# A change to a kernel

A Trainium2 kernel in raw Bass. Each change is traced through the code before it is run; then its result is given, and at the end why.

## The inputs

From the reference program:

~~~python
kernel_name = 'mk_gnn_preln_d4_gnn_r32_ba7d56'
~~~

The reference program's inputs, by name, type and shape:

~~~text
x: float32 [3125, 64]
src: int32 [53125]
dst: int32 [53125]
edge_attr_3: float32 [53125, 3]
edge_attr_64: float32 [53125, 64]
edge_weight: float32 [53125]
L0_gnn_W_self: float32 [64, 64]
L0_gnn_b_self: float32 [64]
L0_gnn_W_neigh: float32 [64, 64]
L0_gnn_b_neigh: float32 [64]
L1_gnn_Wd1: float32 [3, 64]
L1_gnn_bd1: float32 [64]
L1_gnn_g1: float32 [64]
L1_gnn_b1: float32 [64]
L1_gnn_Wd2: float32 [64, 64]
L1_gnn_bd2: float32 [64]
L1_gnn_g2: float32 [64]
L1_gnn_b2: float32 [64]
L1_gnn_W1: float32 [64, 64]
L1_gnn_W2: float32 [64, 64]
L1_gnn_W3: float32 [64, 64]
L2_gnn_u: float32 [16, 64]
L2_gnn_W1: float32 [128, 64]
L2_gnn_b1: float32 [64]
L2_gnn_g1: float32 [64]
L2_gnn_be1: float32 [64]
L2_gnn_W2: float32 [128, 64]
L2_gnn_b2: float32 [64]
L2_gnn_g2: float32 [64]
L2_gnn_be2: float32 [64]
~~~

## The kernel

This version passes the check below. Parts that the changes do not touch are left out, as marked.

~~~python
import numpy as np
import concourse.bass as bass
from concourse import mybir
from contextlib import ExitStack
F32 = mybir.dt.float32
BF16 = mybir.dt.bfloat16
F32R = mybir.dt.float32r
I32 = mybir.dt.int32
U8 = mybir.dt.uint8
U16 = mybir.dt.uint16
U32 = mybir.dt.uint32
ALU = mybir.AluOpType
ACT = mybir.ActivationFunctionType
AX = mybir.AxisListType.X
N, D, E = 3125, 64, 53125
CH = 512
J = CH // 128
HALF = -(-E // (2 * CH)) * CH
NCH = HALF // CH
NIT = NCH // 2
B0 = E - HALF
OVER = HALF - B0
LASTA = CH - OVER
NB = -(-N // 128)
NBP = NB + 1
NPAIR = NBP // 2
NLAST = N - (NB - 1) * 128
PARTS = {"a": slice(0, 16), "b": slice(16, NB)}
PAIRS = {"a": range(0, 8), "b": range(8, NPAIR)}
NQ = NIT // 2
NROW = 2 * NCH
NX = 3 * J
NFIRST = 4
NU = -(-NB // 4)
MULTIPLIED = {2: [c for c in range(NCH) if c % 13 in (1, 3, 6, 8, 11)], 3: [c for c in range(NCH) if c % 5 in (1, 3)]}
FETCHED = {layer: [c for c in range(NCH) if c not in some] for layer, some in MULTIPLIED.items()}
ACT_U = {2: (2, 5), 3: (1, 4)}
DVE_U = {layer: tuple(u for u in range(NU) if u not in some) for layer, some in ACT_U.items()}
NW = NBP * D
NV = NB * D
NSCRATCH = 13504
HR, HC = 125, E // 125
HSTEP = 2 * 8
HPRE = HC - NIT * HSTEP
BIG = 1e30
EPS = 1e-5
def build(nc, T, out):
    ctx = ExitStack()
    with ctx:
        def sb(name, shape, dt=F32):
            return ctx.enter_context(nc.sbuf_tensor(name, shape, dt))
        sems = {}
        def S(name, slot=None):
            key = name if slot is None else f"{name} [{slot}]"
            if key not in sems:
                sems[key] = ctx.enter_context(nc.semaphore(key.replace(" ", "_").strip("]").replace("[", "")))
            return sems[key]
# ... lines 58 to 68 left out
        def past(n, each=1):
            return (n + 1) * each
        def n_chunks(before, n, each=1):
            return past(n + before * NIT, each)
        def n_gathered(layer, n):
            return {0: 0, 1: 0, 2: NQ, 3: NQ + len(FETCHED[2]) // 4}[layer] * 128 + n * 128
        def n_same(chunks, c):
            return sum(1 for other in chunks if other <= c and other % 2 == c % 2)
        def tile(layer, m, u):
            sets = len(onehot[layer]) // NU
            return onehot[layer][m % sets * NU + u]
        def n_used(layer, m, u):
            sets = len(onehot[layer]) // NU
            return (m - sets) * NU + u + 1 if m >= sets else None
        def after(layer, m):
            some = MULTIPLIED[layer] + [NCH]
            return range(some[m] + 1, some[m + 1])
        def n_last_rows(layer, part):
            return 16 * (layer + 1) * (PARTS[part].stop - PARTS[part].start)
        def n_scan_stored(layer, n):
            return n_chunks((0, 1, None, 2)[layer], n, 16)
        def n_scanned(layer, n):
            return n_chunks(layer, n)
        def n_out_transposed(layer, n):
            return n_chunks(layer, n)
        def n_evacuated(layer, n):
            return n_chunks(layer, n)
        def n_in_transposed(layer, n):
            return n_chunks((0, 1, None, 2)[layer], n)
# ... lines 98 to 116 left out
        def stage(name):
            engine = next(e for e in stages if name in stages[e])
            return S(f"{engine} stages"), stages[engine].index(name) + 1
        def stage_of(name):
            counted.append(name)
            return stage(name)[0]
        counted = []
        def dram(name, shape):
            return nc.dram_tensor(name, shape, F32, kind="Internal").ap()
# ... lines 126 to 131 left out
        src_row = nc.dram_tensor("src_row", (2, HALF), U16, kind="Internal").ap()
        quarter_dram = nc.dram_tensor("src_quarter", (2, NCH, 3, CH), U8, kind="Internal").ap()
        keep_dram = nc.dram_tensor("keep_rows", (2, HALF), U8, kind="Internal").ap()
        def rounded_over(name, shape):
            with nc.sbuf_tensor(name, shape, F32R) as operands:
                return operands
# ... lines 138 to 143 left out
        W = sb("W", [128, 12, 128])
# ... lines 145 to 153 left out
        both = sb("both", [128, 128])
        small = sb("small", [128, 8, 32])
        rowidx = sb("rowidx", [128, NB], U32)
        node_i = sb("node_i", [128, NB], I32)
# ... lines 158 to 165 left out
        BROWS = 2 * 32 + 1
# ... lines 167 to 171 left out
        wgt = sb("wgt", [128, J, NROW])
        rowcol = sb("rowcol", [128, 2, NU])
        ea3_r = rounded_over("rounded_ea3", [128, 2 * CH])
        ea3 = sb("ea3", [128, NCH, X3])
        Gring = [sb(f"gathered{k}", [128, J * 2 * 2 * D]) for k in range(2)]
        def Gw(k, width, m=0):
            n = J * 2 * width
            return Gring[k][:, m * n:(m + 1) * n].rearrange("p (j h d) -> p j h d", h=2, d=width)
        def pair(k, m, j):
            return Gring[k][:, m * CH + j * 2 * D:m * CH + (j + 1) * 2 * D]
# ... lines 182 to 184 left out
        P = ctx.enter_context(nc.psum_tensor("psum", [128, 8, 512], F32))
        PF = P[:, :, :].rearrange("p b n -> p (b n)")
        def take(start, whole=arena):
            at = [start]
            def f(n):
                at[0] += n
                assert at[0] <= whole.shape[1]
                return whole[:, at[0] - n:at[0]]
            return f
# ... lines 194 to 223 left out
        onehot = {2: [*[kept(2 * CH) for _ in range(3)], *[spare_r[:, n * 2 * CH:(n + 1) * 2 * CH] for n in range(2)],
                      ea3_r[:, :], ostage_r[:, :]], 3: [exact(2 * CH) for _ in range(2 * NU)]}
        rowb = [spared(CH).bitcast(U16) for _ in range(2)]
        quarter = [spared(3 * CH // 4).bitcast(U8).rearrange("p (q e) -> p q e", q=3) for _ in range(2)]
        rows = [spared(CH) for _ in range(2)]
# ... lines 229 to 255 left out
        def halves_of(arr, w=1):
            return bass.AP(tensor=arr.tensor, offset=0, ap=[[B0 * w, 2], [1, HALF * w]])
        def chunk(arr, i, k, w=1):
            return halves_of(arr, w)[:, bass.ds(i * (2 * CH * w) + k * CH * w, CH * w)] \
                .rearrange("h (p x) -> p h x", x=J * w)
        def at(i, k, n=CH):
            return bass.ds(i * (2 * n) + k * n, n)
        def scan_rows(layer, i, k):
            return segs[layer].rearrange("(h e) d -> h e d", h=2)[:, bass.ds(i * (2 * CH) + k * CH, CH), :] \
                .rearrange("h (p j) d -> p h (j d)", j=J)
        def events(i, first=False):
            return 0 if first else i * 4 - 2
        def scans_stored(engine, layer):
            for k in range(4 if layer == 2 else 2):
                if layer == 2:
                    engine.wait_ge(S("L2 scan stored", k), past(NIT // 2, 16))
                else:
                    engine.wait_ge(S("scan stored", k), n_scan_stored(layer, NIT))
# ... lines 274 to 276 left out
        def _(sp):
            def load_by_row(dst, src, done, w=1):
                for hf in range(2):
                    sp.dma_start(dst[hf * NCH:(hf + 1) * NCH, :],
                                 bass.AP(tensor=src.tensor, offset=hf * B0 * w, ap=[[CH * w, NCH], [1, CH * w]])) \
                        .then_inc(S(done), 16)
# ... lines 283 to 302 left out
            def load_blocks(done, matrices):
                for sl in halves:
                    for slot, m in matrices:
                        sp.dma_start(W[sl, slot, sl], m).then_inc(S(done), 16)
# ... lines 307 to 327 left out
            def load_keep():
                for first, end, done in ((0, NFIRST * CH, "first keep loaded"), (NFIRST * CH, HALF, "keep loaded")):
                    for hf in range(2):
                        sp.dma_start(keep[halves[hf], first:end], keep_dram[hf, first:end].partition_broadcast(64)) \
                            .then_inc(S(done), 16)
            load_keep()
            def store_scan(layer, i, k):
                sp.wait_ge(S("evacuated", k), n_evacuated(layer, i + 1))
                sp.dma_start(scan_rows(layer, i, k), ostage[k][:, :, :, :].rearrange("p h j d -> p h (j d)")) \
                    .then_inc(S("scan stored", k), 16)
# ... lines 338 to 344 left out
            def tail_row(layer, w):
                scans_stored(sp, layer)
                sp.dma_start(tail[:, 0:w], segs[layer][B0 - 1, :].partition_broadcast(128)) \
                    .then_inc(S("tail loaded", layer), 16)
            def node_table(layer, made, src):
                for part, r in PARTS.items():
                    sp.wait_ge(*stage(f"{made} {part}"))
                    sp.dma_start(tab[layer].rearrange("(b p) d -> p b d", p=128)[:, r, :], src[:, r, :]) \
                        .then_inc(S("table stored", layer), 16)
            tail_row(0, D)
            node_table(1, "w3 copied", tabs)
            def load_d(i, k):
                sp.dma_start(dch[k], d_dram[:, at(i, k)]).then_inc(S("d loaded", k), 16)
# ... lines 358 to 363 left out
            def l1_store(i, k):
                sp.wait_ge(S("evacuated", k), n_evacuated(1, i + 1))
                sp.dma_start(scan_rows(1, i, k), ostage1[k].rearrange("p h j d -> p h (j d)")) \
                    .then_inc(S("scan stored", k), 16)
            def l1_body(i, first=False, more=True):
                for k in range(2):
                    if more:
                        sp.wait_ge(S("u made", k), past(i + 1))
                        load_d(i + 1, k)
                    if k == 1:
                        l1_store(i, 0)
                    elif not first:
                        l1_store(i - 1, 1)
# ... lines 377 to 385 left out
            def load_rows(layer, m):
                if m >= 2:
                    sp.wait_ge(S(f"L{layer} DVE onehots made"), (m - 1) * len(DVE_U[layer]))
                    if ACT_U[layer]:
                        sp.wait_ge(S(f"L{layer} distances made"), (m - 1) * len(ACT_U[layer]))
                c = MULTIPLIED[layer][m]
                for hf in range(2):
                    sp.dma_start(rowb[m % 2][:, hf * CH:(hf + 1) * CH],
                                 src_row[hf, c * CH:(c + 1) * CH].partition_broadcast(128)) \
                        .then_inc(S(f"L{layer} rows loaded", m % 2), 16)
            def load_quarters(layer, m):
                if m >= 2:
                    sp.wait_ge(S(f"L{layer} quarters picked", 1), m - 1)
                for hf in range(2):
                    sp.dma_start(quarter[m % 2][halves[hf], :, :],
                                 quarter_dram[hf, MULTIPLIED[layer][m]].partition_broadcast(64)) \
                        .then_inc(S(f"L{layer} quarters loaded", m % 2), 16)
            def load_ea(c):
                if c >= 2:
                    sp.wait_ge(S("ea transposed", c % 2), past((c - 2) // 2 + 1))
                for hf in range(2):
                    sp.dma_start(ea_ring[c % 2][:, :, hf, :],
                                 T["edge_attr_64"][c * CH + hf * B0:(c + 1) * CH + hf * B0, :]
                                 .rearrange("(p j) d -> p j d", j=J)).then_inc(S("ea loaded", c % 2), 16)
# ... lines 410 to 473 left out
            def gather_chunk(layer, k, i, out, done):
                for j in range(J):
                    for hf in range(2):
                        pool.indirect_dma_start(
                            out=out[:, j, hf, :], out_offset=None, in_=tab[layer],
                            in_offset=bass.IndirectOffsetOnAxis(
                                ap=idx[:, j, hf * NCH + 2 * i + k:hf * NCH + 2 * i + k + 1].bitcast(U32), axis=0)) \
                            .then_inc(done, 16)
            def first_gathers():
                for n in range(NQ):
                    for m in range(2):
                        for k in range(2):
                            i = n * 2 + m
                            if n:
                                pool.wait_ge(S("L0 msg made", k), past(i - 1))
                            gather_chunk(0, k, i, Gw(k, D, m), S("gathered", 2 * m + k))
            def wide_gathers():
                for i in range(NIT):
                    for k in range(2):
                        pool.wait_ge(S("L1 split", k), past(i))
                        gather_chunk(1, k, i, Gw(k, 2 * D), S("wide gathered", k))
# ... lines 495 to 532 left out
        def _(pe):
            def to_channels(src, made, done, part=None, b=0):
                pe.wait_ge(*stage(made))
                for q in PAIRS[part] if part else range(NPAIR):
                    last = nc.tensor.transpose(PF[:, b * 512 + q * 128:b * 512 + (q + 1) * 128],
                                               src[:, 2 * q:2 * q + 2, :].rearrange("p b d -> p (b d)"), ident[:, :])
                last.then_inc(stage_of(done), 1)
            def linear(rhs, b, done, part=None):
                for q in PAIRS[part] if part else range(NPAIR):
                    last = nc.tensor.matmul(PF[:, b * 512 + q * 128:b * 512 + (q + 1) * 128],
                                            hT[:, q * 128:(q + 1) * 128], rhs, start=True, stop=True)
                last.then_inc(stage_of(done), 1)
            def rows_transposed(rows, n, bank, done):
                for t in range(n):
                    last = nc.tensor.transpose(P[:, bank + t // 4, t % 4 * NROW:(t % 4 + 1) * NROW], rows[:, t::n],
                                               ident[0:NROW, 0:NROW])
                last.then_inc(stage_of(done), 1)
# ... lines 550 to 568 left out
            def x3_transposes(m, event=None):
                if event is not None:
                    pe.wait_ge(S("gelu made"), past(event))
                for k in range(2):
                    last = nc.tensor.transpose(P[0:X3, 4, k * 128:(k + 1) * 128],
                                               ea3[:, 2 * m + k, :], ident[:, :])
                last.then_inc(S("x3 transposed"), 1)
            def mlp1_products(m, first=False):
                pe.wait_ge(S("x3 copied"), m + 1)
                if not first:
                    pe.wait_ge(S("norms1 made"), m)
                for k in range(2):
                    last = nc.tensor.matmul(P[:, k, :], x3t[0:X3 + 1, k * 128:(k + 1) * 128],
                                            Wd1[:, :, :].rearrange("p r d -> p (r d)"), start=True, stop=True)
                last.then_inc(S("mlp1 made"), 1)
            def mlp2_products():
                for k in range(2):
                    nc.tensor.matmul(P[:, 2 + k, :], bones[0:BROWS, :], brow3[0:BROWS, :], start=True, stop=True)
                    for j in range(J):
                        last = nc.tensor.matmul(P[:, 2 + k, j * 128:(j + 1) * 128], y1[k][:, j::J], W[:, WD2, :],
                                                start=False, stop=True, skip_group_check=True)
                last.then_inc(S("mlp2 made"), 1)
            def norm_transpose(layer, k):
                for j in range(J):
                    last = nc.tensor.transpose(P[:, 4, j::J],
                                               mlp[layer][:, k * CH + j * 128:k * CH + (j + 1) * 128], ident[:, :])
                last.then_inc(S("norm transposed"), 1)
            def l0_in(i, k):
                pe.wait_ge(S("L0 msg made", k), past(i + 1))
                pe.wait_ge(S("scanned", 1 - k), n_scanned(0, i + k))
                for j in range(J):
                    last = nc.tensor.transpose(P[:, 5, j::J], msg[k][:, j * 128:(j + 1) * 128], ident[:, :])
                last.then_inc(S("in transposed", k), 1)
            def l0_out(i, k):
                pe.wait_ge(S("scanned", k), n_scanned(0, i + 1))
                pe.wait_ge(S("evacuated", 1 - k), n_evacuated(0, i + k))
                for j in range(J):
                    last = nc.tensor.transpose(P[:, 6, j * 128:(j + 1) * 128], scanb[k][:, j::J], ident[:, :])
                last.then_inc(S("out transposed", k), 1)
            def l0_hist(i):
                pe.wait_ge(S("onehots made"), i + 1)
                for t in range(HSTEP):
                    last = nc.tensor.matmul(P[:, 7, 0:NB], one_p[0:HR, t * 128:(t + 1) * 128],
                                            one_b[0:HR, t * NB:(t + 1) * NB], start=False, stop=True,
                                            skip_group_check=True)
                last.then_inc(S("hist added"), 1)
# ... lines 615 to 650 left out
            pe.wait_ge(*stage("counts copied"))
            nc.tensor.matmul(P[:, 7, 64:64 + NB], upper[:, :], small[:, 0, 0:NB], start=True, stop=True)
            nc.tensor.matmul(P[:, 7, 96:96 + NB], ones[:, :], small[:, 0, 0:NB], start=True, stop=True) \
                .then_inc(stage_of("prefix made"), 1)
            mlp2_products()
# ... lines 656 to 659 left out
            pe.wait_ge(*stage("span parts made"))
            nc.tensor.matmul(P[:, 7, 128:130], ones[:, :], small[:, 7, 0:2], start=True, stop=True) \
                .then_inc(stage_of("span parts summed"), 1)
            pe.wait_ge(*stage("rows indexed"))
# ... lines 664 to 681 left out
            def l1_out_m(i, k):
                pe.wait_ge(S("m scanned", k), past(i + 1))
                pe.wait_ge(S("m evacuated", 1 - k), past(i + k))
                for j in range(J):
                    last = nc.tensor.transpose(P[:, 2, j * 128:(j + 1) * 128], mrun[k][:, 1 + j:CH + 1:J], ident[:, :])
                last.then_inc(S("m transposed", k), 1)
            def l1_out(i, k):
                pe.wait_ge(S("scanned", k), n_scanned(1, i + 1))
                pe.wait_ge(S("evacuated", 1 - k), n_evacuated(1, i + k))
                for n, run in enumerate((srun[k], orun[k])):
                    for j in range(J):
                        last = nc.tensor.transpose(P[:, 3 + n, j * 128:(j + 1) * 128], run[:, j::J], ident[:, :])
                last.then_inc(S("out transposed", k), 1)
# ... lines 695 to 721 left out
            def multiply(layer, m, hf, bank):
# ... lines 723 to 725 left out
                for u in range(NU):
# ... lines 727 to 730 left out
                    for t in range(2):
                        b = 4 * u + 2 * t
                        for n in range(len(parts[layer]) if b < NB else 0):
                            last = nc.tensor.matmul(P[:, bank + t, :],
                                                    parts[layer][n][:, b:b + 2, :].rearrange("p b d -> p (b d)"),
                                                    tile(layer, m, u)[:, hf * CH:(hf + 1) * CH],
                                                    start=(u == 0 and n == 0), stop=(b + 4 >= NB and n == len(parts[layer]) - 1))
                    if hf == 1:
# ... lines 739 to 741 left out
            def ea_transposes(c):
                k = c % 2
                pe.wait_ge(S("ea loaded", c % 2), (c // 2 + 1) * 32)
                pe.wait_ge(S("eaT copied", k), past(c // 2))
                for j in range(J):
                    last = nc.tensor.transpose(P[:, k, j::J], ea_ring[c % 2][:, j, :, :].rearrange("p h d -> p (h d)"),
                                               ident[:, :])
                last.then_inc(S("ea transposed", k), 1)
# ... lines 750 to 774 left out
            def combine(tag):
                for n, name in enumerate(("mean", "var")):
                    pe.wait_ge(*stage(f"{tag} {name} part made"))
                    nc.tensor.matmul(P[:, 7, n:n + 1], both[:, :], bn[:, 2 + n:3 + n], start=True, stop=True) \
                        .then_inc(stage_of(f"{tag} {name} summed"), 1)
# ... lines 780 to 809 left out
            def l3_out(i, k):
                pe.wait_ge(S("scanned", k), n_scanned(3, i + 1))
                pe.wait_ge(S("evacuated", k), n_evacuated(3, i))
                for j in range(J):
                    last = nc.tensor.transpose(P[:, 6 + k, j * 128:(j + 1) * 128], scanb[k][:, j::J], ident[:, :])
                last.then_inc(S("out transposed", k), 1)
            def l3_in(c):
                g = FETCHED[3].index(c)
                pe.wait_ge(S("gathered", g % 4), n_gathered(3, g // 4 + 1))
                if g >= 2:
                    before = FETCHED[3][g - 2]
                    pe.wait_ge(S("scanned", before % 2), n_scanned(3, before // 2 + 1))
                for j in range(J):
                    last = nc.tensor.transpose(P[:, 4 + g % 2, j::J], pair(g % 2, g // 2 % 2, j), ident[:, :])
                last.then_inc(S("in transposed", g % 2), 1)
# ... lines 825 to 837 left out
        def _(act):
            def copy(dst, src, need, done, scale=1.0):
                act.wait_ge(*stage(need))
                nc.scalar.activation(dst, src, ACT.Copy, scale=scale).then_inc(stage_of(done), 1)
            def evacuate(layer, i, k, bank):
                act.wait_ge(S("out transposed", k), n_out_transposed(layer, i + 1))
                act.wait_ge(S("scan stored", k), n_scan_stored(layer, i))
                nc.scalar.activation(ostage[k][:, :, :, :].rearrange("p h j d -> p j h d"),
                                     P[:, bank, :].rearrange("p (j h d) -> p j h d", h=2, d=D), ACT.Copy) \
                    .then_inc(S("evacuated", k), 1)
# ... lines 848 to 858 left out
            def x3_copy(m):
                act.wait_ge(S("x3 transposed"), m + 1)
                nc.scalar.activation(x3t[0:X3, :], P[0:X3, 4, 0:256], ACT.Copy).then_inc(S("x3 copied"), 1)
            def squares(layer, n):
                act.wait_ge(S(f"mlp{layer + 1} made"), n + 1)
                nc.scalar.activation(square[layer], PF[:, layer * 2 * CH:(layer + 1) * 2 * CH], ACT.Square) \
                    .then_inc(S(f"squares{layer + 1} made"), 1)
            def gelu1(k, event):
                act.wait_ge(S("norm transposed"), event)
                nc.scalar.activation(y1[k], P[:, 4, :], ACT.Gelu, bias=cols[:, B1:B1 + 1],
                                     scale=cols[:, G1:G1 + 1]).then_inc(S("gelu made"), 1)
            def gelu2(slot, k, event):
                act.wait_ge(S("norm transposed"), event)
                nc.scalar.activation(dout[slot][:, k * CH:(k + 1) * CH], P[:, 4, :], ACT.Gelu, bias=cols[:, B2:B2 + 1],
                                     scale=cols[:, G2:G2 + 1]).then_inc(S("gelu made"), 1)
            def second_gelus(n, slot, event):
                act.wait_ge(S("d stored", slot), past(n, 16))
                for k in range(2):
                    gelu2(slot, k, event + k)
                act.wait_ge(S("gelu made"), past(event + 1))
                act.dma_start(d_dram[:, bass.ds((n * 2 + slot) * (2 * CH), 2 * CH)], dout[slot]) \
                    .then_inc(S("d stored", slot), 16)
# ... lines 881 to 905 left out
            def copy_channels(dst, need, done, part):
                c = slice(PAIRS[part].start * 128, PAIRS[part].stop * 128)
                copy(dst[:, c], PF[:, c], f"{need} {part}", f"{done} {part}")
            def copy_nodes(dst, bank, need, done, part, scale=1.0):
                r = PARTS[part]
                copy(dst[:, r, :], PF[:, bank * 512:bank * 512 + NV].rearrange("p (b d) -> p b d", d=D)[:, r, :],
                     f"{need} {part}", f"{done} {part}", scale=scale)
# ... lines 913 to 923 left out
            def l1_evacuate_run(i, k, n):
                return nc.scalar.activation(
                    ostage1[k][:, :, :, n * D:(n + 1) * D].rearrange("p h j d -> p j h d"),
                    P[:, 2 + n, :].rearrange("p (j h d) -> p j h d", h=2, d=D), ACT.Copy)
            def l1_evacuate_m(i, k):
                act.wait_ge(S("m transposed", k), past(i + 1))
                act.wait_ge(S("scan stored", k), n_scan_stored(1, i))
                l1_evacuate_run(i, k, 0).then_inc(S("m evacuated", k), 1)
            def l1_evacuate(i, k):
                act.wait_ge(S("out transposed", k), n_out_transposed(1, i + 1))
                for n in (1, 2):
                    last = l1_evacuate_run(i, k, n)
                last.then_inc(S("evacuated", k), 1)
            def l1_negate(i, k):
                act.wait_ge(S("m scanned", k), past(i))
                nc.scalar.activation(neg[k], keep[:, at(i, k)], ACT.Copy, scale=BIG, bias=-BIG) \
                    .then_inc(S("neg made", k), 1)
# ... lines 941 to 970 left out
            def distances_and_onehots(layer, m):
# ... lines 972 to 974 left out
                def distances(n):
                    if made + n >= len(temps):
                        act.wait_ge(S(f"L{layer} ACT onehots made"), made + n - len(temps) + 1)
                    nc.scalar.activation(temps[(made + n) % len(temps)], rowb[m % 2], ACT.Abs,
                                         bias=rowcol[:, 1, ACT_U[layer][n]:ACT_U[layer][n] + 1]).then_inc(S(f"L{layer} distances made"), 1)
                for n in range(len(temps) - 1):
                    distances(n)
                for n, u in enumerate(ACT_U[layer]):
# ... lines 983 to 985 left out
                    if n_used(layer, m, u):
                        act.wait_ge(S(f"L{layer} onehots used"), n_used(layer, m, u))
                    nc.scalar.activation(tile(layer, m, u), temps[(made + n) % len(temps)], ACT.Relu, scale=-1.0, bias=1.0) \
                        .then_inc(S(f"L{layer} ACT onehots made"), 1)
            def first_quarter(layer, m, hf, bank):
                if hf == 0:
                    act.wait_ge(S(f"L{layer} first half multiplied"), m + 1)
                else:
                    act.wait_ge(S(f"L{layer} onehots used"), (m + 1) * NU)
                nc.scalar.activation(rows[m % 2][halves[hf], :], P[0:64, bank, :], ACT.Copy) \
                    .then_inc(S(f"L{layer} first quarter copied", hf), 1)
            def copy_eaT(c):
                i, k = c // 2, c % 2
                act.wait_ge(S("ea transposed", k), past(i + 1))
                act.wait_ge(S("ea product made", k), past(i))
                nc.scalar.activation(eaT[k][:, :], P[:, k, :], ACT.Copy).then_inc(S("eaT copied", k), 1)
# ... lines 1002 to 1025 left out
            def activate(m):
                pair_m = arena[:, bass.ds(m * (2 * CH), 2 * CH)]
                nc.scalar.activation(pair_m, pair_m, ACT.Silu, bias=bn[:, 6:7], scale=bn[:, 5:6]) \
                    .then_inc(S("edges activated"), 1)
            def l2_evacuate(n, slot):
                i, k = n * 2 + slot // 2, slot % 2
                act.wait_ge(S("out transposed", k), n_out_transposed(2, i + 1))
                act.wait_ge(S("L2 scan stored", slot), past(n, 16))
                nc.scalar.activation(ostage2[slot].rearrange("p h j d -> p j h d"),
                                     P[:, k, :].rearrange("p (j h d) -> p j h d", h=2, d=D), ACT.Copy) \
                    .then_inc(S("evacuated", k), 1)
            def l2_body(n, more=True):
                for slot in range(4):
                    if more and slot % 2 == 0:
                        activate(n * 2 + 2 + slot // 2)
                    l2_evacuate(n, slot)
# ... lines 1042 to 1073 left out
        def _(dve):
            v = nc.vector
            steps = [0]
            def step(ins):
                steps[0] += 1
                ins.then_inc(S("dve step"), 1)
                dve.wait_ge(S("dve step"), steps[0])
            def bc(colmat, r=slice(0, NB)):
                return colmat[:, r].unsqueeze(2).to_broadcast([128, r.stop - r.start, D])
            def rsqrt(n, step, tuned=False):
                arg, res, t = (rs[:, m, n] for m in range(3))
                magic, first = (0x5f1ffff9, (0.703952253, 2.38924456)) if tuned else (0x5f3759df, (0.5, 3.0))
                step(v.tensor_scalar(t.bitcast(I32), arg.bitcast(I32), 1, None, ALU.arith_shift_right))
                step(v.tensor_scalar(res.bitcast(I32), t.bitcast(I32), -1.0, float(magic), ALU.mult, ALU.add))
                for c, m in (first, *[(0.5, 3.0)] * (1 if tuned else 2)):
                    step(v.scalar_tensor_tensor(t, res, -c, arg, ALU.mult, ALU.mult))
                    step(v.tensor_tensor(t, t, res, ALU.mult))
                    step(v.scalar_tensor_tensor(res, t, c * m, res, ALU.add, ALU.mult))
            def layernorm_relu(dst, done, r=slice(0, NB)):
                xs, xc, hs = x[:, r, :], tmp[:, r, :], dst[:, r, :]
                s1, s2 = small[:, 1, r], small[:, 2, r]
                step(v.reduce_sum(s1, xs, axis=AX))
                step(v.tensor_scalar(s1, s1, 1.0 / D, None, ALU.mult))
                step(v.tensor_tensor(xc, xs, bc(small[:, 1, :], r), ALU.subtract))
                step(v.tensor_tensor(hs, xc, xc, ALU.mult))
                step(v.reduce_sum(s2, hs, axis=AX))
                step(v.tensor_scalar(rs[:, 0, r], s2, 1.0 / D, EPS, ALU.mult, ALU.add))
                rsqrt(r, step)
                step(v.scalar_tensor_tensor(hs, xc, 0.0, bc(rs[:, 1, :], r), ALU.max, ALU.mult))
                dve.sem_inc(stage_of(done), 1)
            def add_to_x(bank, r=slice(0, NB)):
                step(v.tensor_tensor(x[:, r, :], x[:, r, :],
                                     PF[:, bank * 512:bank * 512 + NV].rearrange("p (b d) -> p b d", d=D)[:, r, :],
                                     ALU.add))
            step(v.memset(dst_rows[:, 0:1], -1))
            step(v.memset(x[:, NB - 1:NBP, :], 0.0))
# ... lines 1110 to 1118 left out
            dve.wait_ge(S("dst rows loaded"), 64)
            step(v.tensor_tensor(keep_rows, dst_rows[:, 1:CH + 1], dst_rows[:, 0:CH], ALU.is_equal))
            dve.wait_ge(*stage("indices transposed"))
            step(v.tensor_copy(idx[:, :, :].rearrange("p j r -> p (j r)"), P[:, 7, 0:J * NROW]))
# ... lines 1123 to 1126 left out
            dve.wait_ge(S("weights loaded"), 16 * 18)
            for m, s in ((Wd1[:, :, :], small[0:X3 + 1, 3, 0:2 * J]),
                         (brow[:, :, :], small[0:BROWS, 5, 0:2 * J]),
                         (W[:, WD2, :].rearrange("p (a d) -> p a d", d=D), small[:, 4, 0:2])):
                step(v.reduce_sum(s, m, axis=AX))
                step(v.tensor_scalar(s, s, 1.0 / D, None, ALU.mult))
# ... lines 1133 to 1151 left out
            def onehots(first, n):
                for key, dst, w in ((dst_p, one_p, 128), (dst_b, one_b, NB)):
                    last = v.tensor_tensor(dst[0:HR, 0:n * w].rearrange("p (t c) -> p t c", c=w),
                                           key[0:HR, first].unsqueeze(2).to_broadcast([HR, n, w]),
                                           iota_p[0:HR, 0:w].unsqueeze(1).to_broadcast([HR, n, w]), ALU.is_equal)
                return last
            onehots(slice(0, HPRE), HPRE).then_inc(stage_of("first onehots made"), 1)
# ... lines 1159 to 1162 left out
            step(v.tensor_scalar(quarter_i, quarter_i, 3, None, ALU.bitwise_and))
            step(v.scalar_tensor_tensor(upper_i, upper_i, -384.0, src_rows, ALU.mult, ALU.add))
            for q in range(1, 4):
                step(v.tensor_scalar(quarter_rows[:, q - 1, :], quarter_i, float(q), None, ALU.is_equal))
            step(v.scalar_tensor_tensor(row_u, quarter_i, -128.0, upper_i, ALU.mult, ALU.add))
            dve.sem_inc(stage_of("index parts made"), 1)
            step(v.tensor_copy(rowcol[:, 0, :], node_i[:, 0:NU]))
            step(v.tensor_scalar(rowcol[:, 1, :], rowcol[:, 0, :], -1.0, None, ALU.mult))
            step(v.memset(scanb[1][:, CH - 1:CH], 0.0))
            def norms(layer, n, transposed=None):
                made = [0]
                name = f"norm{layer + 1} step"
                def norm_step(ins):
                    made[0] += 1
                    ins.then_inc(S(name), 1)
                    dve.wait_ge(S(name), n * 9 + made[0])
# ... lines 1179 to 1182 left out
                dve.wait_ge(S(f"squares{layer + 1} summed"), n + 1)
                norm_step(v.tensor_scalar(rs[:, 0, r], rs[:, 2, r], 1.0 / D, EPS, ALU.mult, ALU.add))
                rsqrt(r, norm_step, tuned=True)
                assert made[0] == 9
# ... lines 1187 to 1192 left out
            def l0_message(n, m, k):
                i = n * 2 + m
                dve.wait_ge(S("gathered", 2 * m + k), n_gathered(0, n + 1))
                dve.wait_ge(S("in transposed", k), n_in_transposed(0, i))
                v.tensor_tensor(msg[k].rearrange("p (j h d) -> p j h d", h=2, d=D), Gw(k, D, m),
                                wgt[:, :, :].rearrange("p j (h c) -> p j h c", h=2)[:, :, :, bass.ds(i * 2 + k, 1)]
                                .to_broadcast([128, J, 2, D]), ALU.mult).then_inc(S("L0 msg made", k), 1)
            def l0_scan(i, k):
                dve.wait_ge(S("in transposed", k), n_in_transposed(0, i + 1))
                dve.wait_ge(S("scanned", 1 - k), n_scanned(0, i + k))
                dve.wait_ge(S("out transposed", k), n_out_transposed(0, i))
                v.tensor_tensor_scan(scanb[k][:, :], keep[:, at(i, k)], P[:, 5, :],
                                     scanb[1 - k][:, CH - 1:CH], ALU.mult, ALU.add).then_inc(S("scanned", k), 1)
            def count(i):
                dve.wait_ge(S("hist added"), past(i))
                onehots(bass.ds(i * HSTEP + HPRE, HSTEP), HSTEP).then_inc(S("onehots made"), 1)
# ... lines 1209 to 1220 left out
                l0_scan(i, 1)
            dve.wait_ge(*stage("edge weights copied"))
            dve.wait_ge(S("first keep loaded"), 32)
            l0_message(0, 0, 0)
            norms(0, 0)
            dve.wait_ge(*stage("first hist added"))
            l0_body(0, 0, first=True)
            l0_body(0, 1)
            dve.wait_ge(S("keep loaded"), 32)
            with dve.Fori(1, NQ - 1) as n:
                for m in range(2):
                    l0_body(n, m)
            l0_body(NQ - 1, 0)
            l0_body(NQ - 1, 1, more=False)
            cnt, pre, tot, incl, end, ge = (small[:, n, 0:NB] for n in range(6))
            dve.wait_ge(S("hist added"), past(NIT))
            step(v.tensor_copy(cnt, P[:, 7, 0:NB]))
            dve.sem_inc(stage_of("counts copied"), 1)
            dve.wait_ge(*stage("prefix made"))
            step(v.tensor_copy(pre, P[:, 7, 64:64 + NB]))
            step(v.tensor_copy(tot, P[:, 7, 96:96 + NB]))
            step(v.tensor_tensor_scan(incl, ones[:, 0:NB], tot, 0.0, ALU.mult, ALU.add))
            step(v.tensor_tensor(end, incl, tot, ALU.subtract))
            step(v.tensor_tensor(end, end, pre, ALU.add))
            step(v.tensor_scalar(ge, end, float(B0 + 1), None, ALU.is_ge))
            step(v.tensor_tensor(span[:, :], end, cnt, ALU.subtract))
            step(v.tensor_scalar(span[:, :], span[:, :], float(B0), None, ALU.is_lt))
            step(v.tensor_tensor(span[:, :], span[:, :], ge, ALU.mult))
            step(v.tensor_scalar(end, end, -1.0, 0.0, ALU.add, ALU.max))
            step(v.scalar_tensor_tensor(end, ge, float(OVER), end, ALU.mult, ALU.add))
            step(v.tensor_copy(rowidx[:, :], end))
            dve.sem_inc(stage_of("rowidx made"), 1)
            norms(1, NIT - 1)
            for n, key in ((0, end), (1, pre)):
                if n == 1:
                    step(v.tensor_copy(pre, node_i[:, :]))
                step(v.tensor_tensor(incl, span[:, :], key, ALU.mult))
                step(v.reduce_sum(small[:, 7, n:n + 1], incl, axis=AX))
            dve.sem_inc(stage_of("span parts made"), 1)
            step(v.tensor_scalar(degpos[:, :], cnt, 0.0, None, ALU.is_gt))
            step(v.tensor_tensor(solo[:, :], degpos[:, :], span[:, :], ALU.subtract))
            step(v.tensor_scalar(end, cnt, 1.0, None, ALU.max))
            step(v.reciprocal(end, end))
            step(v.tensor_tensor(invdeg[:, :], degpos[:, :], end, ALU.mult))
            dve.wait_ge(*stage("span parts summed"))
            step(v.tensor_copy(spanidx[:, :], P[:, 7, 128:130]))
            dve.sem_inc(stage_of("rows indexed"), 1)
            for hf, (ne, nn) in zip(halves, ((B0, (NPAIR - 1) * 128 + NLAST), (HALF, (NPAIR - 1) * 128))):
                step(v.memset(bnw[hf, 0:1], ne / E))
                step(v.memset(bnw[hf, 1:2], nn / N))
            for hf in halves:
                for hg in halves:
                    step(v.tensor_copy(both[hf, hg], ident[hf, hf]))
            dve.wait_ge(S("later weights loaded"), 16 * 16)
            for n in range(2):
                step(v.tensor_tensor(x[:, 0:NB, :], x[:, 0:NB, :],
                                     bias0[:, n, :].unsqueeze(1).to_broadcast([128, NB, D]), ALU.add))
            dve.wait_ge(*stage("self made"))
            add_to_x(4)
            dve.sem_inc(stage_of("x self added"), 1)
            aggs = agg[:, 0:NV].rearrange("p (b d) -> p b d", d=D)
            def merge_sum(layer, factor, done=None, then=None):
                spanf = small[:, 6, 0:NB]
                dve.wait_ge(S("tail loaded", layer), 16)
                step(v.tensor_tensor(spanf, span[:, :], factor, ALU.mult))
                step(v.tensor_tensor(tmp[:, 0:NB, :], tail[:, 0:D].unsqueeze(1).to_broadcast([128, NB, D]), bc(spanf),
                                     ALU.mult))
                step(v.memset(tmp[:, NB:NBP, :], 0.0))
                for part, r in PARTS.items():
                    dve.wait_ge(S(f"last rows {part}"), n_last_rows(layer, part))
                    step(v.tensor_tensor(aggs[:, r, :], aggs[:, r, :], bc(factor, r), ALU.mult))
                    step(v.tensor_tensor(tmp[:, r, :], tmp[:, r, :], aggs[:, r, :], ALU.add))
                    if done:
                        dve.sem_inc(stage_of(f"{done} {part}"), 1)
                    else:
                        then(part, r)
            merge_sum(0, invdeg[:, :], "L0 merged")
            for part, r in PARTS.items():
                dve.wait_ge(*stage(f"neigh made {part}"))
                add_to_x(4, r)
                layernorm_relu(h, f"h1 made {part}", r)
            step(v.memset(mrun[1][:, CH:CH + 1], -BIG))
            step(v.memset(srun[1][:, CH - 1:CH], 0.0))
            step(v.memset(orun[1][:, CH - 1:CH], 0.0))
            with dve.Fori(0, NIT) as i:
                for k in range(2):
                    dve.wait_ge(S("d loaded", k), past(i + 1, 16))
                    dve.wait_ge(S("L1 w2 transposed", k), past(i + 1))
                    v.tensor_tensor(soft[k][:, CH:2 * CH], P[:, 0, :], dch[k], ALU.add).then_inc(S("logits made", k), 1)
                    dve.wait_ge(S("out transposed", k), n_out_transposed(1, i))
                    dve.wait_ge(S("m scanned", 1 - k), past(i + k))
                    v.tensor_copy(mrun[k][:, 0:1], mrun[1 - k][:, CH:CH + 1]).then_inc(S("m carried", k), 1)
                    dve.wait_ge(S("in transposed", k), n_in_transposed(1, i + 1))
                    v.tensor_tensor(val[k], P[:, 1, :], dch[k], ALU.add).then_inc(S("u made", k), 1)
                    dve.wait_ge(S("neg made", k), past(i + 1))
                    dve.wait_ge(S("logits made", k), past(i + 1))
                    dve.wait_ge(S("m carried", k), past(i + 1))
                    v.tensor_tensor_scan(mrun[k][:, 1:CH + 1], neg[k], soft[k][:, CH:2 * CH], mrun[k][:, 0:1],
                                         ALU.add, ALU.max).then_inc(S("m scanned", k), 1)
                    dve.wait_ge(S("m scanned", k), past(i + 1))
                    v.tensor_tensor(soft[k][:, 0:CH], mrun[k][:, 0:CH], mrun[k][:, 1:CH + 1], ALU.subtract)
                    v.tensor_tensor(soft[k][:, CH:2 * CH], soft[k][:, CH:2 * CH], mrun[k][:, 1:CH + 1], ALU.subtract) \
                        .then_inc(S("diff made", k), 1)
                    damp, num = soft[k][:, 0:CH], soft[k][:, CH:2 * CH]
                    dve.wait_ge(S("expd made", k), past(i + 1))
                    dve.wait_ge(S("u made", k), past(i + 1))
                    v.scalar_tensor_tensor(damp, damp, 1.0, keep[:, at(i, k)], ALU.min, ALU.mult) \
                        .then_inc(S("damp made", k), 1)
                    v.tensor_tensor(val[k], num, val[k], ALU.mult).then_inc(S("eu made", k), 1)
                    dve.wait_ge(S("damp made", k), past(i + 1))
                    dve.wait_ge(S("scanned", 1 - k), n_scanned(1, i + k))
                    v.tensor_tensor_scan(srun[k], damp, num, srun[1 - k][:, CH - 1:CH],
                                         ALU.mult, ALU.add).then_inc(S("s scanned", k), 1)
                    dve.wait_ge(S("eu made", k), past(i + 1))
                    dve.wait_ge(S("s scanned", k), past(i + 1))
                    v.tensor_tensor_scan(orun[k], damp, val[k], orun[1 - k][:, CH - 1:CH],
                                         ALU.mult, ALU.add).then_inc(S("scanned", k), 1)
            def twice(vector):
                return vector.unsqueeze(1).to_broadcast([128, 2, D])
            fA, fB = factors[:, 0:D], factors[:, D:2 * D]
            so = span_row[:, D:3 * D].rearrange("p (n d) -> p n d", d=D)
            tso = tail_so.rearrange("p (n d) -> p n d", d=D)
            dve.wait_ge(S("tail loaded", 1), 16)
            dve.wait_ge(S("span rows"), 32)
            step(v.tensor_tensor(fA, tail[:, 0:D], span_w1, ALU.add))
            step(v.tensor_tensor(fB, span_row[:, 0:D], span_w1, ALU.add))
            step(v.tensor_tensor(span_max, fA, fB, ALU.max))
            step(v.tensor_tensor(factors.rearrange("p (n d) -> p n d", d=D), factors.rearrange("p (n d) -> p n d", d=D),
                                 twice(span_max), ALU.subtract))
            dve.sem_inc(stage_of("merge diffs made"), 1)
            dve.wait_ge(*stage("merge factors made"))
            step(v.tensor_tensor(so, so, twice(fB), ALU.mult))
            step(v.tensor_tensor(tso, tail[:, D:3 * D].rearrange("p (n d) -> p n d", d=D), twice(fA), ALU.mult))
            dve.sem_inc(stage_of("L1 tail merged"), 1)
            step(v.tensor_tensor(so, so, tso, ALU.add))
            step(v.reciprocal(so[:, 0, :], so[:, 0, :]))
            step(v.tensor_tensor(span_max, so[:, 1, :], so[:, 0, :], ALU.mult))
            step(v.tensor_tensor(tmp[:, 0:NB, :], span_max.unsqueeze(1).to_broadcast([128, NB, D]), bc(span[:, :]),
                                 ALU.mult))
            step(v.tensor_tensor(x[:, 0:NB, :], x[:, 0:NB, :], tmp[:, 0:NB, :], ALU.add))
            g = agg.rearrange("p (b d) -> p b d", d=3 * D)
            sB, oB = g[:, :, D:2 * D], g[:, :, 2 * D:3 * D]
            for part, r in PARTS.items():
                dve.wait_ge(S(f"last rows {part}"), n_last_rows(1, part))
                step(v.reciprocal(sB[:, r, :], sB[:, r, :]))
                step(v.tensor_tensor(oB[:, r, :], oB[:, r, :], sB[:, r, :], ALU.mult))
                step(v.tensor_tensor(oB[:, r, :], oB[:, r, :], bc(solo[:, :], r), ALU.mult))
                step(v.tensor_tensor(x[:, r, :], x[:, r, :], oB[:, r, :], ALU.add))
                layernorm_relu(h, f"h2 made {part}", r)
            def split_table(layer, table, done):
                blocks = slice(0, table.shape[1])
                upper = agg[:, 0:NW].rearrange("p (b d) -> p b d", d=D)
                if table.shape[1] < NBP:
                    step(v.memset(upper[:, NB:NBP, :], 0.0))
                    step(v.memset(tmp[:, NB:NBP, :], 0.0))
                step(v.tensor_scalar(upper[:, blocks, :].bitcast(I32), table.bitcast(I32), -4096, None, ALU.bitwise_and))
                step(v.tensor_tensor(tmp[:, blocks, :], table, upper[:, blocks, :], ALU.subtract))
                step(v.tensor_copy(parts[layer][0], upper))
                step(v.tensor_copy(parts[layer][1], tmp))
                dve.sem_inc(stage_of(done), 1)
            def make_onehots(layer, m, blocks):
                dve.wait_ge(S(f"L{layer} rows loaded", m % 2), 32 * (m // 2 + 1))
                for u in blocks:
                    if n_used(layer, m, u):
                        dve.wait_ge(S(f"L{layer} onehots used"), n_used(layer, m, u))
                    v.tensor_scalar(tile(layer, m, u), rowb[m % 2], rowcol[:, 0, u:u + 1], None, ALU.is_equal) \
                        .then_inc(S(f"L{layer} DVE onehots made"), 1)
            def pick(layer, m, hf, bank):
                dve.wait_ge(S(f"L{layer} quarters loaded", m % 2), 32 * (m // 2 + 1))
                dve.wait_ge(S(f"L{layer} first quarter copied", hf), m + 1)
                for q in range(1, 4):
                    picked = v.copy_predicated(rows[m % 2][halves[hf], :], quarter[m % 2][halves[hf], q - 1, :],
                                               P[halves[q % 2], bank + q // 2, :])
                    if q < 3:
                        step(picked)
                picked.then_inc(S(f"L{layer} quarters picked", hf), 1)
            def edge_stats(c):
                i, k = c // 2, c % 2
                dve.wait_ge(S("hidden made", k), past(i + 1))
                if c in MULTIPLIED[2]:
                    m = MULTIPLIED[2].index(c)
                    dve.wait_ge(S("L2 quarters picked", 1), m + 1)
                    v.scalar_tensor_tensor(arena[:, at(i, k)], arena[:, at(i, k)], 0.0, rows[m % 2], ALU.add, ALU.add) \
                        .then_inc(S("rows added"), 1)
                    dve.wait_ge(S("rows added"), m + 1)
                v.bn_stats(stats[:, c * 6:(c + 1) * 6], arena[:, at(i, k)]).then_inc(S("stats made"), 1)
            dve.wait_ge(*stage("w1a copied b"))
            split_table(2, tabs[:, 0:NB, 0:D], "w1a split")
            make_onehots(2, 0, DVE_U[2])
            for m, c in enumerate(MULTIPLIED[2]):
                more = m + 1 < len(MULTIPLIED[2])
                pick(2, m, 0, 4)
                if m == 0:
                    edge_stats(0)
                if more:
                    make_onehots(2, m + 1, DVE_U[2][:3])
                pick(2, m, 1, 6)
                edge_stats(c)
                if more:
                    make_onehots(2, m + 1, DVE_U[2][3:])
                for other in after(2, m):
                    edge_stats(other)
            dve.wait_ge(S("stats made"), NCH)
            step(v.bn_stats(stats[0:64, (NCH - 1) * 6:NCH * 6], arena[0:64, (NCH - 1) * CH:(NCH - 1) * CH + LASTA]))
            step(v.bn_aggr(bn[:, 0:2], stats[:, :]))
            def batchnorm(tag, wcol, gcol, bcol):
                share = bnw[:, wcol:wcol + 1]
                step(v.tensor_tensor(bn[:, 2:3], bn[:, 0:1], share, ALU.mult))
                dve.sem_inc(stage_of(f"{tag} mean part made"), 1)
                dve.wait_ge(*stage(f"{tag} mean summed"))
                step(v.tensor_copy(bn[:, 4:5], P[:, 7, 0:1]))
                step(v.tensor_tensor(bn[:, 7:8], bn[:, 0:1], bn[:, 4:5], ALU.subtract))
                step(v.tensor_tensor(bn[:, 7:8], bn[:, 7:8], bn[:, 7:8], ALU.mult))
                step(v.tensor_tensor(bn[:, 7:8], bn[:, 7:8], bn[:, 1:2], ALU.add))
                step(v.tensor_tensor(bn[:, 3:4], bn[:, 7:8], share, ALU.mult))
                dve.sem_inc(stage_of(f"{tag} var part made"), 1)
                dve.wait_ge(*stage(f"{tag} var summed"))
                step(v.tensor_scalar(rs[:, 0, 0:1], P[:, 7, 1:2], EPS, None, ALU.add))
                rsqrt(slice(0, 1), step)
                step(v.tensor_tensor(bn[:, 5:6], rs[:, 1, 0:1], cols[:, gcol:gcol + 1], ALU.mult))
                step(v.tensor_tensor(bn[:, 7:8], bn[:, 5:6], bn[:, 4:5], ALU.mult))
                step(v.tensor_tensor(bn[:, 6:7], cols[:, bcol:bcol + 1], bn[:, 7:8], ALU.subtract))
                dve.sem_inc(stage_of(f"{tag} ready"), 1)
            batchnorm("edge bn", 0, LG1, LBE1)
            step(v.memset(scanb[1][:, CH - 1:CH], 0.0))
            dve.wait_ge(S("first keep loaded"), 64)
            dve.wait_ge(S("keep loaded"), 64)
            with dve.Fori(0, NIT) as i:
                for k in range(2):
                    if k == 0:
                        dve.wait_ge(S("edges activated"), i + 1)
                    dve.wait_ge(S("scanned", 1 - k), n_scanned(2, i + k))
                    dve.wait_ge(S("out transposed", k), n_out_transposed(2, i))
                    v.tensor_tensor_scan(scanb[k][:, :], keep[:, at(i, k)], arena[:, at(i, k)],
                                         scanb[1 - k][:, CH - 1:CH], ALU.mult, ALU.add).then_inc(S("scanned", k), 1)
            merge_sum(2, invdeg[:, :], "L2 merged")
            dve.wait_ge(*stage("z copied"))
            z = tabs[:, 0:NPAIR, :].rearrange("p b d -> p (b d)")
            for n in range(3):
                step(v.bn_stats(stats[:, n * 6:(n + 1) * 6], z[:, n * 512:(n + 1) * 512]))
            step(v.bn_stats(stats[0:64, 18:24], z[0:64, 1536:1536 + NLAST]))
            step(v.bn_aggr(bn[0:64, 0:2], stats[0:64, 0:24]))
            step(v.bn_aggr(bn[64:128, 0:2], stats[64:128, 0:18]))
            batchnorm("node bn", 1, LG2, LBE2)
            step(v.memset(h[:, NB:NBP, :], 0.0))
            for part, r in PARTS.items():
                dve.wait_ge(*stage(f"z transposed {part}"))
                add_to_x(0, r)
                layernorm_relu(h, f"h3 made {part}", r)
            split_table(3, h, "h3 split")
            step(v.memset(scanb[1][:, CH - 1:CH], 0.0))
            def l3_scan(c):
                i, k = c // 2, c % 2
                if c in MULTIPLIED[3]:
                    m = MULTIPLIED[3].index(c)
                    dve.wait_ge(S("L3 quarters picked", 1), m + 1)
                    made = rows[m % 2]
                else:
                    g = FETCHED[3].index(c)
                    dve.wait_ge(S("in transposed", g % 2), n_in_transposed(3, g // 2 + 1))
                    made = P[:, 4 + g % 2, :]
                dve.wait_ge(S("scanned", 1 - k), n_scanned(3, i + k))
                dve.wait_ge(S("out transposed", k), n_out_transposed(3, i))
                v.tensor_tensor_scan(scanb[k][:, :], keep[:, at(i, k)], made,
                                     scanb[1 - k][:, CH - 1:CH], ALU.mult, ALU.add).then_inc(S("scanned", k), 1)
            make_onehots(3, 0, DVE_U[3])
            l3_scan(0)
            for m, c in enumerate(MULTIPLIED[3]):
                more = m + 1 < len(MULTIPLIED[3])
                pick(3, m, 0, 0)
                if more:
                    make_onehots(3, m + 1, DVE_U[3][:-1])
                pick(3, m, 1, 2)
                l3_scan(c)
                if more:
                    make_onehots(3, m + 1, DVE_U[3][-1:])
                for other in after(3, m):
                    l3_scan(other)
            def finish(part, r):
                step(v.tensor_tensor(x[:, r, :], x[:, r, :], tmp[:, r, :], ALU.add))
                dve.sem_inc(stage_of(f"x4 made {part}"), 1)
            merge_sum(3, degpos[:, :], then=finish)
        for names in stages.values():
            got = [n for n in counted if n in names]
            assert got == list(names), [(a, b) for a, b in zip(got + [None] * 9, names) if a != b][:3]
def kernel(**inputs):
    import concourse.bacc as bacc
    from concourse.bass_utils import run_bass_kernel_spmd as run
    nc = bacc.Bacc("TRN2", target_bir_lowering=False, num_devices=1)
    arrays, args = {}, {}
    for name, value in inputs.items():
        value = np.ascontiguousarray(value)
        arrays[f"in_{name}"] = value
        args[name] = nc.dram_tensor(f"in_{name}", value.shape, mybir.dt.from_np(value.dtype),
                                    kind="ExternalInput").ap()
    out = nc.dram_tensor("out_x", (N, D), F32, kind="ExternalOutput").ap()
    build(nc, args, out)
    return run(nc, [arrays], core_ids=[0]).results[0]["out_x"]
~~~

## The check

Each version is built for the chip and then run in the instruction-level simulator with its race detector on. The run must end, and the outputs must be finite and agree with the reference within bounds. A version can fail by a data race, a semaphore race, a deadlock, NaN or inf, wrong values, a read of memory that it has not written, or a refusal by the build. The simulator fills memory that was never written with NaN and refuses most reads of bytes that still belong to an earlier tile.

## Change 1, to the kernel above

~~~diff
--- before.py
+++ after.py
@@ -1383,7 +1383,8 @@
                 for u in blocks:
                     if n_used(layer, m, u):
                         dve.wait_ge(S(f"L{layer} onehots used"), n_used(layer, m, u))
-                    v.tensor_scalar(tile(layer, m, u), rowb[m % 2], rowcol[:, 0, u:u + 1], None, ALU.is_equal) \
+                    v.tensor_scalar(tile(layer, m, u), rowb[m % 2], rowcol[:, 0, u:u + 1], None, ALU.is_equal, ALU.add,
+                                    accum_out=small[:, 6, u:u + 1]) \
                         .then_inc(S(f"L{layer} DVE onehots made"), 1)
             def pick(layer, m, hf, bank):
                 dve.wait_ge(S(f"L{layer} quarters loaded", m % 2), 32 * (m // 2 + 1))
~~~

### Trace

1. The single hunk is in `make_onehots`. `v.tensor_scalar(... None, ALU.is_equal)` gains a second operator `ALU.add` and `accum_out=small[:, 6, u:u + 1]`. It touches the one-hot tiles, `rowb`, `rowcol`, plane 6 of `small` and the semaphore `L{layer} DVE onehots made`. The increment, still 1 per instruction, and all waits keep their text.

2. Shapes. N = 3125 gives NB = 25 and NU = 7. `small` is `[128, 8, 32]` F32, so plane 6 holds columns 0..31 and u up to 6 fits. `DVE_U[2]` = (0, 1, 3, 4, 6) and `DVE_U[3]` = (0, 2, 3, 5, 6). The accumulator is [128, 1] F32, and the tile and `rowb` are 1024 wide on 128 partitions. No space is added.

3. Does the new operator alter the tile? The second scalar is `None`, so `ALU.add` has no operand to add elementwise; paired with an accumulator output it reads as the reduction along the row. The tile then still receives 0.0 or 1.0. The Trainium skill names a `tensor_scalar` form that also writes out its accumulator, but does not give the builder's argument order; this leaves some doubt. If it adds nothing to the tile, PE's products are unchanged.

4. Is the form legal? VectorE reads `rowb` as U16 and `rowcol[:, 0, u:u + 1]` as an F32 pointer scalar, all in SBUF, and writes SBUF. The accumulator is F32, not a low-precision type, and not int32. A row matches a given u in at most 128 of its values per element pattern; sums are at most 1024, finite and exact.

5. Who else uses plane 6? The printed setup uses `small` planes 3, 4 and 5 for weight means, and `cnt, pre, tot, incl, end, ge` are planes 0 to 5. PE reads `small[:, 0, 0:NB]` and `small[:, 7, 0:2]`. `layernorm_relu` uses planes 1 and 2. Only `spanf = small[:, 6, 0:NB]` in `merge_sum` meets the new write. Whether left-out lines name plane 6 cannot be seen.

6. Could the accumulator destroy a live `spanf`? `merge_sum(0, ...)` writes it and reads it through `bc(spanf)`, each in `step`, which waits for completion. The first `make_onehots(2, 0, ...)` comes much later. `merge_sum(2, ...)` and `merge_sum(3, ...)` each rewrite all 25 columns by `step(v.tensor_tensor(spanf, span[:, :], factor, ALU.mult))` before reading. No value is carried across.

7. Is an accumulator write still in flight when the next one to the same column starts? Within one call, the columns differ: 0, 1, 3, 4, 6. Take layer 2, m = 0 then m = 1. Between them stands `pick(2, 0, 0, 4)`, which waits on `L2 first quarter copied` [0] >= 1; ACT posts that after `L2 first half multiplied` >= 1. That product reads all seven tiles, though the PE wait on `DVE onehots made` is in the partly left-out `multiply`. A middle trip, m to m + 1, repeats this with m + 1. For the split call, `DVE_U[2][:3]` covers 0, 1, 3 and `DVE_U[2][3:]` covers 4, 6, so they stay disjoint.

8. Layer 3, m = 0: `make_onehots(3, 0, ...)`, then `l3_scan(0)`, then `pick(3, 0, 0, 0)` with the same chain, then `[:-1]` and `[-1:]`, disjoint again. After the last m, `more` is false, and `pick` has waited before `merge_sum(3)` rewrites plane 6. Between the layers, the `step` calls of `merge_sum(2)` close the reuse.

9. Does the extra output break the count? The Trainium skill calls this op two instructions on the engine, the main one and an accumulator read. In the code one instruction object takes one `then_inc`, so `load_rows`, waiting for `(m - 1) * len(DVE_U[layer])` (5 for m = 2), sees the same values. The completion still follows the read of `rowb` and the tile write.

10. Does the start-quadrant hang apply? There is one tensor input, starting at partition 0, and the pointer scalar also starts at 0; the instruction never has two SBUF tensor inputs.

11. Forecast: the version passes. The riskiest new access is the accumulator write into plane 6 shared with `spanf`; it is closed by the full rewrite of `spanf` under `step` in each `merge_sum`, and its repetition by the wait in `pick`. The residual risk is the builder's reading of `ALU.add` with a `None` scalar.

Verdict before the run: it passes the check (chance of passing: 77 in 100).

### Result

The version passed the check. It also gave the right result on a Trainium2 chip.

## Why change 1 passed

A near version failed with a data race:

~~~text
RaceCondition: Single-core race (core 0)
WRITE(small) without proper synchronization with prior op WRITE(small) which is DVE instruction #1463, but this WRITE is only synchronized with DVE instructions through #1462.
[cut]
~~~

From that version to this one:

~~~diff
--- before.py
+++ after.py
@@ -1385,5 +1385,5 @@
                         dve.wait_ge(S(f"L{layer} onehots used"), n_used(layer, m, u))
                     v.tensor_scalar(tile(layer, m, u), rowb[m % 2], rowcol[:, 0, u:u + 1], None, ALU.is_equal, ALU.add,
-                                    accum_out=small[:, 6, 0:1]) \
+                                    accum_out=small[:, 6, u:u + 1]) \
                         .then_inc(S(f"L{layer} DVE onehots made"), 1)
             def pick(layer, m, hf, bank):
~~~

The easiest place to break is inside `make_onehots`. Its loop issues one `v.tensor_scalar` per `u` and increments `L{layer} DVE onehots made`, but DVE never waits on that count between trips. The only wait there, on `L{layer} onehots used`, concerns an earlier product's use of a tile, not the previous DVE instruction. Two trips are therefore unordered, and only disjoint outputs keep them safe. `accum_out=small[:, 6, u:u + 1]` gives each `u` its own column: 0, 1, 3, 4, 6 in layer 2 and 0, 2, 3, 5, 6 in layer 3.

The near version wrote `small[:, 6, 0:1]` on every trip. Its message fits: WRITE(small) against WRITE(small) of DVE instruction #1463, ordered only through #1462, the one before. The pair is likely the first two trips of `make_onehots(2, 0, DVE_U[2])`; the message does not name it.

Within a layer, a column returns only at the next `m`, after a `pick` whose `step(picked)` and wait on `first quarter copied` stand between. `merge_sum` rewrites all of `spanf` under `step` before reading it. The rule comes from the message: a DVE write needs a wait or an explicit drain behind an earlier DVE write of the same bytes. No printed line reads the sums themselves.

The trace in hindsight. The forecast was right. Step 7 decided it: disjoint columns within a call, `pick` between calls. Step 4 has no support where it says "at most 128 of its values": a row compares 1024 values, and no printed line caps the matches at 128; its bound of 1024 holds. The result settles step 3's doubt: `ALU.add` with a `None` scalar leaves the one-hots right, on the chip too. It also settles step 9: the extra output leaves the semaphore counts sound. Step 7 leaned on the left-out part of `multiply`, as it said; the printed `step(picked)` gives a wait without that part. Step 5 could not see plane 6 in left-out lines; the pass shows no harmful use.

To carry over. When an accumulator output is added to a DVE instruction in a loop with no wait between trips, check that each trip writes its own bytes, then find the wait that stands before the same bytes are written again or reused.
